# A change to a kernel

A Trainium2 kernel in raw Bass. Each change is traced through the code before it is run; then its result is given, and at the end why.

## The inputs

From the reference program:

~~~python
kernel_name = 'mk_adaln_d2_jaxref_r8_0219d5'
~~~

The reference program's inputs, by name, type and shape:

~~~text
L0_attn_x: float32 [8, 512, 128]
L0_attn_norm1_g: float32 [128]
L0_attn_norm1_b: float32 [128]
L0_attn_qkv_w: float32 [384, 128]
L0_attn_proj_w: float32 [128, 128]
L0_attn_proj_b: float32 [128]
L0_attn_norm2_g: float32 [128]
L0_attn_norm2_b: float32 [128]
L0_attn_fc1_w: float32 [512, 128]
L0_attn_fc1_b: float32 [512]
L0_attn_fc2_w: float32 [128, 512]
L0_attn_fc2_b: float32 [128]
L0_ffn_Wg: float32 [8, 128, 512]
L0_ffn_Wu: float32 [8, 128, 512]
L0_ffn_Wd: float32 [8, 512, 128]
L0_c: float32 [8, 128]
L0_wmod: float32 [128, 768]
L1_attn_Wqkv: float32 [128, 384]
L1_attn_Wout: float32 [128, 128]
L1_attn_head_scales: float32 [8]
L1_attn_head_dirs: float32 [8, 3]
L1_ffn_Wq: float32 [16, 64, 128]
L1_ffn_Wk: float32 [16, 64, 128]
L1_ffn_Wv: float32 [8, 64, 128]
L1_ffn_Ws: float32 [16, 8, 128]
L1_ffn_Wd: float32 [16, 8, 128]
L1_ffn_Wo: float32 [8, 128, 64]
L1_c: float32 [8, 128]
L1_wmod: float32 [128, 768]
~~~

## The kernel

This version passes the check below. Parts that the changes do not touch are left out, as marked.

~~~python
from contextlib import ExitStack
import concourse.bass as bass
from concourse import mybir
F32 = mybir.dt.float32
F32R = mybir.dt.float32r
BF16 = mybir.dt.bfloat16
ALU = mybir.AluOpType
ACT = mybir.ActivationFunctionType
X_AXIS = mybir.AxisListType.X
P = 128
NB = 8
T = 512
NT = T // P
H0, D0 = 16, 8
NJ = 4
NE = 8
H1, D1 = 8, 16
HS, DS = 16, 64
NP = HS // 2
VW = DS + 1
# ... lines 21 to 30 stand in the diff
BIG = 3.0e38
MASKED = -1.0e30
SA0, CA0, GA0, SB0, CB0, GB0, SA1, CA1, GA1, SB1, CB1, GB1 = range(12)
LNS = 6
N1, N2 = NT * H1, NT * HS
A1 = 7
E1 = A1 + N1 + 3
MARKS = {"load": 1, "attn0": 24, "moe_in": 3, "experts": NE * NJ, "attn1": E1 + 6, "gates": 13,
# ... lines 39 to 45 stand in the diff
    return n - by_vector(n, by_v)
def by_vector(n, by_v):
    return sum(m < n for m in by_v)
def head_steps():
    steps = [("queries", 0), ("queries", 1)]
    for m in range(N2):
# ... lines 52 to 83 stand in the diff
def weight(name, m):
    return HEAD1_SHARE if name == "attn1" and A1 < m <= E1 else FINISH_SHARE if name == "finish" else 1
def mark_of(k):
    return k + 1 if k < BEGIN else k + 1 - BEGIN if k < FINISH_AT else (k - FINISH_AT) // 2 + 1 if k < CLOSE_AT else k + 1 - CLOSE_AT
def step_of(k):
    return (*HEAD_STEPS[k], TURN[k]) if 0 <= k < len(HEAD_STEPS) else ("rest", 0, 0)
def build(nc, a, row_table, out):
    ctx = ExitStack()
    with ctx:
        def sb(name, shape, dt=F32):
            return ctx.enter_context(nc.sbuf_tensor(name, shape, dt))
        def sem(name, per=0):
            s = ctx.enter_context(nc.semaphore(name))
            return s, per
# ... lines 98 to 102 left out
        head_of16 = sb("head_of16", [P, H1])
# ... lines 104 to 114 left out
        Wd = sb("Wd", [P, 2, NJ, P])
        W1 = sb("W1", [P, 3 * P])
        Wout = sb("Wout", [P, P])
        WqT = sb("WqT", [P, HS * DS])
# ... lines 119 to 125 stand in the diff
        rows1b = sb("rows1b", [P, P])
        HQ = HS // NQ
        xin = sb("xin", [P, NT, P])
# ... lines 129 to 183 left out
        eq = part(1024, [2 * NT * HS, NE])
        cand = part(2048, [2 * NT * HS, NE])
        oh1 = part(3072, [2 * NT * HS, NE])
        oh2 = part(4096, [2 * NT * HS, NE])
        top = sb("top", [P, 2, 2 * NT * HS])
        pick = sb("pick", [P, 2 * NT * HS])
        sigd = sb("sigd", [P, 2, NT * HS])
# ... lines 191 to 197 stand in the diff
        keys = sb("keys", [P, HS, T], F32R)
        q_high = sb("q_high", [P, 3, HS // 2, P], F32R)
        q_low = sb("q_low", [P, 3, HS // 2, P], F32R)
# ... lines 201 to 214 stand in the diff
            return t[:, :].rearrange("p (i c) -> p i c", i=NT)
        def wait(eng, s, b, k):
            number, offset = b
# ... lines 218 to 223 stand in the diff
        const_v = sem("const_v")
        setup_pe = sem("setup_pe")
        setup_v = sem("setup_v")
# ... lines 227 to 229 left out
        rows1b_in = sem("rows1b_in", 16)
        table_out = sem("table_out")
        experts_in = [sem("experts_even", 48 * NE // 2), sem("experts_odd", 48 * NE // 2)]
# ... lines 233 to 258 left out
        fc1_ps = sem("fc1_ps", NJ)
        hid_r = sem("hid_r", NJ)
# ... lines 261 to 266 left out
        gu_g = sem("gu_g", NE * NJ)
        gu_u = sem("gu_u", NE * NJ)
        silu_r = sem("silu_r", NE * NJ)
        act_r = sem("act_r", NE * NJ)
        down_ps = sem("down_ps", NE * NJ)
# ... lines 272 to 300 left out
        masko_r = sem("masko_r", 1)
        pv_ps = sem("pv_ps", NT)
        pv_r = sem("pv_r", NT)
        vprod_r = sem("vprod_r", by_pool(NQ * NT, VALUES_V))
        vprod_v = sem("vprod_v", len(VALUES_V))
        vals_r = sem("vals_r", NQ * NT)
        k_ps = sem("k_ps", NP)
        kh_r = sem("kh_r", HS)
        ks_r = sem("ks_r", NP)
# ... lines 310 to 330 stand in the diff
        raw_qkv = part(0, [3, P])
        raw_proj = part(384, [P])
# ... lines 333 to 337 left out
        raw_wo = part(4096, [4, P])
# ... lines 339 to 360 left out
        turns = ([(raw_qkv[:, i, :], qkvT[:, i * P:(i + 1) * P]) for i in range(3)]
                 + [(raw_proj, projT[:, :])]
                 + [(raw_fc1[:, i, :], fc1T[:, i * P:(i + 1) * P]) for i in range(4)]
                 + [(raw_fc2[:, i, :], fc2T[:, i, :]) for i in range(4)]
# ... lines 365 to 371 stand in the diff
        def schedule(stages, work):
            running = {}
            def marks_of(parts):
                return [(name, b, m) for name, b, *some in parts for m in (some[0] if some else range(1, MARKS[name] + 1))]
# ... lines 376 to 394 left out
        def program(eng, stages):
            def of(names, b, offset=0):
                return [(name, (b, offset)) for name in names]
            def after_heads(b, offset=0):
                return [("finish", (b, offset)), ("values", (b, offset + 1), range(1, CLOSE_BEHIND + 1)), ("close", (b, offset)),
                        ("values", (b, offset + 1), range(CLOSE_BEHIND + 1, BEGIN_BEHIND + 1)), ("begin", (b, offset + 1)),
                        ("values", (b, offset + 1), range(BEGIN_BEHIND + 1, MARKS["values"] + 1))]
            schedule(stages, [(of(FRONT_A, 0), []), (of(("experts",), 0), []),
                              (of(FRONT_B, 0), []), (of(FRONT_A, 1) + of(("experts",), 1), of(("values", "begin"), 0))])
            second = eng.alloc_register("second")
            with eng.Fori(1, NB - 1) as b:
                schedule(stages, [(of(("heads",), b, -1), of(FRONT_B, b) + of(FRONT_A, b, 1))])
                eng.reg_mov(second, b)
                c = eng.snap(second, min_val=1, max_val=NB - 2)
                schedule(stages, [(of(("experts",), c, 1), after_heads(c, -1))])
            last = NB - 1
            schedule(stages, [(of(("heads",), last - 1), of(FRONT_B, last)),
                              (after_heads(last, -1), []), (of(("heads", "finish", "close"), last), [])])
        def queries_of(bank_k, odd):
            return bank_k[DS * odd:DS * odd + DS, :].rearrange("p (a t) -> p a t", a=4)
        def own_half(part, j, odd):
            return part[DS * odd:DS * odd + DS, j % 3, :, :].rearrange("p (a o) t -> p a o t", o=2)[:, :, odd, :]
        def other_half(part, j, odd):
            return part[DS - DS * odd:2 * DS - DS * odd, j % 3, :, :].rearrange("p (a o) t -> p a o t", o=2)[:, :, odd, :]
        def value_piece(n):
            i, q = n // NQ, n % NQ
# ... lines 421 to 431 stand in the diff
                             (3, a["L0_attn_norm2_b"]), (8, a["L0_attn_fc2_b"])):
                sp.dma_start(col_rows[row:row + 1, :], src.rearrange("(o p) -> o p", o=1)).then_inc(small_in[0], 16)
            sp.dma_start(col_rows[4:8, :], a["L0_attn_fc1_b"].rearrange("(j p) -> j p", p=P)).then_inc(small_in[0], 16)
            for i in range(NT):
                sp.dma_start(proj_b_row[:, i, :], a["L0_attn_proj_b"].rearrange("(o p) -> o p", o=1)).then_inc(small_in[0], 16)
            sp.dma_start(crow[0], a["L0_c"]).then_inc(small_in[0], 16)
            sp.dma_start(crow[1], a["L1_c"]).then_inc(small_in[0], 16)
            sp.dma_start(scales, a["L1_attn_head_scales"].rearrange("(o h) -> o h", o=1)).then_inc(small_in[0], 16)
            sp.wait_ge(const_g[0], 3)
            sp.dma_start(dirs.rearrange("o (h d) -> o h d", h=H1)[:, :, 0:3],
                         a["L1_attn_head_dirs"].rearrange("(o h) d -> o h d", o=1)).then_inc(small_in[0], 16)
            sp.dma_start(wmod[0], a["L0_wmod"]).then_inc(small_in[0], 16)
            sp.dma_start(wmod[1], a["L1_wmod"]).then_inc(small_in[0], 16)
            sp.wait_ge(setup_done[0], 1)
            sp.dma_start(row_table, rtab.rearrange("b m c -> b (m c)")).then_inc(table_out[0], 16)
            def expert(b, e):
                wait(sp, down_ps, b, NJ * (e - 1) if e >= 2 else 0)
                sp.dma_start(Wg[:, e % 2, :], a["L0_ffn_Wg"][e, :, :]).then_inc(experts_in[e % 2][0], 16)
                sp.dma_start(Wu[:, e % 2, :], a["L0_ffn_Wu"][e, :, :]).then_inc(experts_in[e % 2][0], 16)
                sp.dma_start(Wd[:, e % 2, :, :], a["L0_ffn_Wd"][e, :, :].rearrange("(j p) c -> p j c", p=P)).then_inc(experts_in[e % 2][0], 16)
            def experts(b):
# ... lines 453 to 456 left out
            def load(b):
                wait(sp, x3_r, b, 0)
                sp.dma_start(xin[:, :, :], a["L0_attn_x"][bass.ds(b[0] + b[1], 1), :, :].rearrange("o (i p) c -> p (o i) c", p=P)).then_inc(x_in[0], 16)
                if isinstance(b[0], int) and sum(b) == 0:
                    sp.wait_ge(table_out[0], 16)
                sp.dma_start(rows0[:, :, :].rearrange("p m c -> p (m c)"), row_table[bass.ds(b[0] + b[1], 1), 0:3 * P].to_broadcast([P, 3 * P])).then_inc(x_in[0], 16)
                wait(sp, WoutG_r, b, 0)
                sp.dma_start(rows1a[:, :], row_table[bass.ds(b[0] + b[1], 1), 3 * P:4 * P].to_broadcast([P, P])).then_inc(rows1a_in[0], 16)
                expert(b, 0)
# ... lines 466 to 481 stand in the diff
            g.memset(ident[:, :], 0.0)
            g.memset(dirs, 0.0)
# ... lines 484 to 486 left out
            g.memset(head_of16[:, :], 1.0)
# ... lines 488 to 493 left out
            g.memset(nmax[:, :], 0.0).then_inc(const_g[0], 3)
# ... lines 495 to 516 left out
            def attn0(b):
# ... lines 518 to 523 left out
                g.tensor_tensor(x2g, x2[:, :, :], rows0[:, 2:3, :].to_broadcast([P, NT, P]), ALU.mult).then_inc(x2g_r[0], 1)
                wait(g, x2g_r, b, 1)
                wait(g, x_in, b, 32)
                g.tensor_tensor(xg[:, :, :], x2g, xin[:, :, :], ALU.add).then_inc(xg_r[0], 1)
# ... lines 528 to 531 left out
            def attn1(b):
# ... lines 533 to 536 left out
                for h in range(H1 // 2, H1):
                    g.tensor_tensor(k1z[:, h, :], k1T, head_of16[:, h:h + 1].to_broadcast([P, T]), ALU.mult).then_inc(k1z_r[1][0], 1)
                wait(g, rows1a_in, b, 16)
                wait(g, out1_ps, b, 0)
                g.tensor_tensor(WoutG[:, :], Wout[:, :], rows1a[:, :], ALU.mult).then_inc(WoutG_r[0], 1)
# ... lines 542 to 544 left out
            def gates(b):
                yield 2
                for r in range(2):
                    wait(g, topk_v, b, 2 + 5 * r)
                    g.tensor_tensor(cand, eq, first_wins[:, :].unsqueeze(1).to_broadcast([P, 2 * NT * HS, NE]), ALU.mult).then_inc(topk_g[0], 1)
# ... lines 550 to 558 left out
                g.tensor_tensor(w1, o1h, sig[:, 0, :].unsqueeze(2).to_broadcast([P, half, NE]), ALU.mult).then_inc(mix_g[0], 1)
                g.tensor_tensor(w2, o2h, sig[:, 1, :].unsqueeze(2).to_broadcast([P, half, NE]), ALU.mult).then_inc(mix_g[0], 1)
                wait(g, mix_g, b, 2)
                g.tensor_tensor(mixf, w1, w2, ALU.add).then_inc(mix_g[0], 1)
# ... lines 563 to 569 stand in the diff
                        if n >= NPROD:
                            wait(g, vals_r, b, n - NPROD + 1)
# ... lines 572 to 601 stand in the diff
                for i in range(src_tiles):
                    last = pe.transpose(dst[:, i * P:(i + 1) * P], src(i), ident[:, :])
                return last
# ... lines 605 to 630 left out
            def ln_turn(b, n, dst):
                wait(pe, ln_n, b, n + 1)
                transposes(dst, lambda i: nrm[:, i, :]).then_inc(ln_T[0], 1)
# ... lines 634 to 690 left out
            def experts(b):
# ... lines 692 to 782 left out
            def values(b):
                wait(pe, pT_r, b, 0)
                wait(pe, oa_r, b, 0)
                for n in range(NQ * NT):
                    if n == 0:
                        for i in range(2):
                            pe.matmul((TB, OB)[i][:, :], hdT[:, i * P:(i + 1) * P], WvT[:, :], start=True, stop=True).then_inc(pv_ps[0], 1)
                    if n % NQ == 0 and n // NQ in (1, 2):
# ... lines 791 to 796 stand in the diff
                        if p < 2:
                            wait(pe, hdB_r, b, 1)
# ... lines 799 to 801 left out
                        pe.matmul((TB, OB)[p % 2][:, :], WkT[:, p * P:(p + 1) * P], hdB[:, :], start=True, stop=True).then_inc(k_ps[0], 1)
# ... lines 803 to 806 left out
            def heads(b):
                wait(pe, ks_r, b, NP)
                yield from steps(b, BEGIN, FINISH_AT)
            def finish(b):
                yield from steps(b, FINISH_AT, CLOSE_AT)
            def close(b):
                yield from steps(b, CLOSE_AT, len(HEAD_STEPS) + 1)
            def steps(b, first, end):
                for k in range(first, end):
# ... lines 816 to 824 stand in the diff
                        last.then_inc(s_ps[0], 1)
                    if kind == "head":
# ... lines 827 to 829 left out
                        if h2 == 0:
                            wait(pe, q_both, b, j + 1)
# ... lines 832 to 847 stand in the diff
                    kind, m, turn = step_of(k - 3)
                    if kind == "head":
                        i, h = m // HS, m % HS
                        if m == 0:
                            wait(pe, vals_r, b, NQ * NT)
                        if h % GROUP == 0 and m >= GROUP:
                            wait(pe, oa_r, b, m // GROUP)
# ... lines 855 to 865 left out
        def _(s):
# ... lines 867 to 873 left out
            s.dma_start(raw_wo.rearrange("p i (a d) -> p (i a) d", a=2), a["L1_ffn_Wo"].rearrange("e f d -> f e d")).then_inc(raw_in[0], 16)
# ... lines 875 to 882 left out
            def ln_out(b, n, dst, src, scale, bias):
                wait(s, ln_T, b, n)
                s.activation(dst, src, ACT.Identity, scale=scale, bias=bias).then_inc(ln_evac[0], 1)
            def attn0(b):
# ... lines 887 to 891 left out
                for k in range(2):
                    wait(s, emin_r, b, 2 + k)
                    s.activation(kexp[:, 2 * k:2 * k + 2, :], kmin[:, 2 * k:2 * k + 2, :], ACT.Exp).then_inc(eexp_r[0], 1)
                    s.activation(v0[:, 2 * k:2 * k + 2, 0:P], (F2, F3)[k][:, :].rearrange("p (i c) -> p i c", i=2)[:, :, P:2 * P], ACT.Copy).then_inc(v0_r[0], 1)
                yield 11
                wait(s, att0_T, b, 1)
                s.activation(attT[:, :], F1[:, :], ACT.Copy).then_inc(attT0_r[0], 1)
# ... lines 899 to 911 left out
            def experts(b):
# ... lines 913 to 919 left out
            def attn1(b):
# ... lines 921 to 924 left out
                s.activation(q1T[:, :], F0[:, :], ACT.Copy).then_inc(q1_r[0], 1)
                wait(s, qkv1_ps, b, 3)
                s.activation(v1[:, :, :, 0:D1], F3[:, :].rearrange("p (i h d) -> p i h d", i=NT, h=H1), ACT.Copy).then_inc(v1_r[0], 1)
                wait(s, k1_r, b, 1)
                for h in range(H1 // 2):
                    s.activation(k1z[:, h, :], k1T, ACT.Copy, scale=head_of16[:, h:h + 1]).then_inc(k1z_r[0][0], 1)
                yield A1
                for n in range(N1 + 2):
                    if n >= 2:
# ... lines 934 to 936 left out
                        s.activation(p1T[:, m % 2, 0:w], F3[:, 0:w], ACT.Copy).then_inc(p1T_r[0], 1)
# ... lines 938 to 946 left out
                s.activation(attT[:, :], F0[:, :], ACT.Copy).then_inc(attT1_r[0], 1)
# ... lines 948 to 962 left out
            def values(b):
                wait(s, vals_r, b, 0)
                for n in range(NQ * NT):
                    if n == 0 or n % NQ == NQ // 2:
                        for i in (0, 1) if n == 0 else (n // NQ + 1,) if 1 <= n // NQ < NT - 1 else ():
                            wait(s, pv_ps, b, i + 1)
                            if i >= 2:
                                wait(s, vals_r, b, NQ * (i - 1))
                            s.activation(pv[:, i % 2, :], (TB, OB, S0, S1)[i][:, :], ACT.Copy).then_inc(pv_r[0], 1)
                    if n % 4 == 3:
                        p = n // 4
                        wait(s, k_ps, b, p + 1)
                        for odd in range(2):
                            r = DS * odd
                            s.activation(keys[r:r + DS, 2 * p + odd, :], (TB, OB)[p % 2][r:r + DS, :], ACT.Copy).then_inc(kh_r[0], 1)
# ... lines 978 to 986 stand in the diff
                    yield n + 1
            def begin(b):
                yield from steps(b, 0, BEGIN)
            def heads(b):
                yield from steps(b, BEGIN, FINISH_AT)
            def finish(b):
                yield from steps(b, FINISH_AT, CLOSE_AT)
            def close(b):
                yield from steps(b, CLOSE_AT, len(HEAD_STEPS) + 1)
            def steps(b, first, end):
                for k in range(first, end):
                    kind, m, _ = step_of(k - 4)
# ... lines 999 to 1007 stand in the diff
                        s.activation(prT[:, m % 2, :], TB[:, :], ACT.Copy).then_inc(pT_r[0], 1)
                    kind, x, _ = step_of(k - 2)
                    if kind == "queries":
                        wait(s, ql_r, b, x + 1)
                        for part in (q_high, q_low):
                            for odd in range(2):
                                last = s.activation(other_half(part, x, odd), own_half(part, x, odd), ACT.Copy)
                        last.then_inc(q_both[0], 1)
                    kind, x, turn = step_of(k)
                    bank_k = (S0, S1)[turn % 2]
                    if kind == "queries":
                        wait(s, s_ps, b, turn)
                        for odd in range(2):
                            last = s.activation(own_half(q_high, x, odd), queries_of(bank_k, odd), ACT.Copy)
                        last.then_inc(s_out[0], 1)
                    if kind == "head":
                        wait(s, nmax_r, b, x + 1)
                        if x >= 2:
                            wait(s, p_T, b, x - 1)
# ... lines 1027 to 1037 stand in the diff
                     "values": values, "begin": begin,
                        "heads": heads, "finish": finish, "close": close})
        @block.vector
        def _(v):
# ... lines 1042 to 1045 left out
            v.tensor_tensor(sdirs.rearrange("o (h d) -> o h d", h=H1), dirs.rearrange("o (h d) -> o h d", h=H1),
                            scales.unsqueeze(2).to_broadcast([1, H1, D1]), ALU.mult).then_inc(const_v[0], 3)
# ... lines 1048 to 1052 left out
            for l in range(2):
                last = v.tensor_tensor(csil[l], crow[l], crec[l], ALU.mult)
            last.then_inc(const_v[0], 2)
            for n in range((NTURN + 3) // 4):
                part = turns[4 * n:4 * n + 4]
                v.wait_ge(setup_pe[0], n + 1)
                for i, (_, dst) in enumerate(part):
# ... lines 1060 to 1065 stand in the diff
            n = (NTURN + 3) // 4
            v.wait_ge(setup_pe[0], n + 1)
            v.tensor_copy(stage[:, 6, 0:2 * NB], bank[2][:, 0:2 * NB])
            v.tensor_copy(cols[:, :], bank[2][:, 2 * NB:2 * NB + 9])
            v.wait_ge(const_g[0], 12)
            v.tensor_tensor(bias_m, bank[3][:, 0:P], block16, ALU.mult).then_inc(setup_v[0], 1)
            v.wait_ge(setup_v[0], n + 1)
            v.scalar_tensor_tensor(out=bias_m, in0=ident[:, :], scalar=D1 ** -0.5, in1=bias_m, op0=ALU.mult, op1=ALU.add).then_inc(setup_v[0], 1)
# ... lines 1074 to 1077 left out
            def floor_gate(g, s, w, k):
                v.tensor_scalar(s, g, 0.0, 2.0, ALU.is_ge, ALU.mult).then_inc(setup_v[0], 1)
                v.wait_ge(setup_v[0], k + 1)
                v.tensor_scalar(s, s, -1.0, None, ALU.add).then_inc(setup_v[0], 1)
                v.wait_ge(setup_v[0], k + 2)
                v.tensor_tensor(w, g, s, ALU.mult).then_inc(setup_v[0], 1)
# ... lines 1084 to 1086 left out
                v.tensor_tensor(g, w, s, ALU.mult).then_inc(setup_v[0], 1)
# ... lines 1088 to 1103 left out
            def stats_of(b, n, src):
# ... lines 1105 to 1113 left out
                v.tensor_scalar(vareps[:, :], mv[:, :, 1], EPS_LN, None, ALU.add).then_inc(ln_eps[0], 1)
# ... lines 1115 to 1191 left out
            def experts(b):
# ... lines 1193 to 1199 left out
            def attn1(b):
# ... lines 1201 to 1214 left out
                for n in range(N1 + 3):
# ... lines 1216 to 1219 left out
                    if n < N1:
# ... lines 1221 to 1224 left out
                        v.tensor_reduce(nmax1[:, n % 2:n % 2 + 1], (F0, F2)[n % 2][:, 0:w], X_AXIS, ALU.max, negate=True).then_inc(nmax1_r[0], 1)
# ... lines 1226 to 1229 left out
                v.reciprocal(rden1[:, :, :], o1[:, :, :, D1]).then_inc(rden1_r[0], 1)
                wait(v, rden1_r, b, 1)
                v.tensor_tensor(att[:, :, :].rearrange("p i (h d) -> p i h d", h=H1), o1[:, :, :, 0:D1],
                                rden1[:, :, :].unsqueeze(3).to_broadcast([P, NT, H1, D1]), ALU.mult).then_inc(att1_r[0], 1)
# ... lines 1234 to 1236 left out
                v.tensor_tensor(x5[:, :, :], tiles(F2), x4[:, :, :], ALU.add).then_inc(x5_r[0], 1)
# ... lines 1238 to 1242 left out
            def gates(b):
# ... lines 1244 to 1249 left out
                v.tensor_reduce(top[:, 0, :], g, X_AXIS, ALU.max).then_inc(topk_v[0], 1)
                for r in range(2):
# ... lines 1252 to 1259 left out
                    v.tensor_reduce(pick[:, :], cand, X_AXIS, ALU.max).then_inc(topk_v[0], 1)
# ... lines 1261 to 1264 left out
                    if r == 0:
                        wait(v, topk_v, b, 4)
                        v.scalar_tensor_tensor(out=g, in0=oh1, scalar=-BIG, in1=g, op0=ALU.mult, op1=ALU.add).then_inc(topk_v[0], 1)
                        yield 6
                        wait(v, topk_v, b, 5)
                        v.tensor_reduce(top[:, 1, :], g, X_AXIS, ALU.max).then_inc(topk_v[0], 1)
                        yield 7
                wait(v, sig_e, b, 1)
                v.tensor_scalar(sigd[:, :, :], sigd[:, :, :], 1.0, None, ALU.add).then_inc(sig_v[0], 1)
                wait(v, sig_v, b, 1)
# ... lines 1275 to 1286 stand in the diff
                        if n >= NPROD:
                            wait(v, vals_r, b, n - NPROD + 1)
                        v.tensor_tensor(*value_piece(n), ALU.mult).then_inc(vprod_v[0], 1)
                    if n >= 1:
                        m = n - 1
                        i, q = m // NQ, m % NQ
                        if m not in values_v(b):
                            wait(v, vprod_r, b, by_pool(m + 1, values_v(b)))
                        else:
                            wait(v, vprod_v, b, by_vector(m + 1, values_v(b)))
                        v.tensor_reduce(vals[:, i, HQ * q:HQ * q + HQ, 0:DS], prod[:, m % NPROD, :].rearrange("p (h d e) -> p h d e", h=HQ, e=NE), X_AXIS, ALU.add).then_inc(vals_r[0], 1)
                    if n % 4 == 3:
                        p = n // 4
                        for odd in range(2):
                            r = DS * odd
                            wait(v, kh_r, b, 2 * p + odd + 1)
                            last = v.tensor_tensor(keys[DS - r:2 * DS - r, 2 * p + odd, :], (TB, OB)[p % 2][r:r + DS, :], keys[r:r + DS, 2 * p + odd, :], ALU.subtract)
                        last.then_inc(ks_r[0], 1)
                    yield n + 1
# ... lines 1306 to 1312 stand in the diff
                yield from steps(b, FINISH_AT, CLOSE_AT)
# ... lines 1314 to 1358 stand in the diff
                     "values": values, "begin": begin,
                        "heads": heads, "finish": finish, "close": close})
NAMES = ['L0_attn_x', 'L0_attn_norm1_g', 'L0_attn_norm1_b', 'L0_attn_qkv_w', 'L0_attn_proj_w', 'L0_attn_proj_b',
# ... lines 1362 to 1365 left out
def kernel(**inputs):
    import numpy as _np
# ... lines 1368 to 1374 stand in the diff
        arrays[f"in_{name}"] = x
        aps[name] = nc.dram_tensor(f"in_{name}", x.shape, _mybir.dt.from_np(x.dtype), kind="ExternalInput").ap()
    out = nc.dram_tensor("out_0", (NB, T, P), F32, kind="ExternalOutput").ap()
    row_table = nc.dram_tensor("row_table", (NB, 5 * P), F32, kind="Internal").ap()
# ... lines 1379 to 1381 left out
~~~

## The check

Each version is built for the chip and then run in the instruction-level simulator with its race detector on. The run must end, and the outputs must be finite and agree with the reference within bounds. A version can fail by a data race, a semaphore race, a deadlock, NaN or inf, wrong values, a read of memory that it has not written, or a refusal by the build. The simulator fills memory that was never written with NaN and refuses most reads of bytes that still belong to an earlier tile. The race detector takes semaphore waits and drains, with what follows from them, as order. Queue order serves between TensorE's matmuls and transposes, except in the row-tile case below; on another engine it does not order a compute instruction's write after an earlier compute instruction's read, whatever the distance. It also counts as data races, when nothing orders them, two engines on one PSUM bank and 32-partition quadrant, reads included; two matmuls from different row tiles of one tiling mode into one bank and quadrant; and two Pool instructions in which different Q7 cores both read or both write the same 16 partitions, the cores being counted from each operand's start partition. A wait on an engine's compute instruction covers its earlier compute instructions. Most reads of SBUF or PSUM bytes last written under another tensor's name are refused, padding included.

## Change 1, to the kernel above

~~~diff
--- before.py
+++ after.py
@@ -21,10 +21,13 @@
 NQ = 8
 GROUP = 4
 NG = HS // GROUP
+TG = 8
+OGN = P // TG
+HALF = OGN // 2
 QUERIES_AT = (8, 11)
-PIECES_AT = 5
-PIECES_BY = 2
-MIXED_AT = 20
+MIXED_AT = (9, 10)
+RESULT_AT = 12
+BUILD_BEFORE = 4
 HEAD1_SHARE, FINISH_SHARE = 0.35, 1.6
 NPROD = 3
 EPS_LN, EPS_ATTN = 1e-5, 1e-6
@@ -39,7 +42,6 @@
          "values": NQ * NT + 1}
 VALUES_V = [n for n in range(NQ * NT) if n % 4 == 3]
 LAST_VALUES_V = [n for n in range(NQ * NT) if n % 2]
-OUTPUTS_V = [n for n in range(NQ * NT) if n // NQ == NT - 1 and n % 2]
 def values_v(b):
     return LAST_VALUES_V if isinstance(b[0], int) and sum(b) == NB - 1 else VALUES_V
 def by_pool(n, by_v):
@@ -52,32 +54,24 @@
         i, h = m // HS, m % HS
         if i < NT - 1 and h in QUERIES_AT:
             steps.append(("queries", 2 * (i + 1) + QUERIES_AT.index(h)))
-        if m >= HS + MIXED_AT and (m - MIXED_AT) % HS == 0:
-            steps.append(("mixed", (m - MIXED_AT) // HS - 1))
-        if m >= HS + MIXED_AT + 2 and (m - MIXED_AT - 2) % HS == 0:
-            steps.append(("result", (m - MIXED_AT - 2) // HS - 1))
+        if i >= 1 and h in MIXED_AT:
+            steps.append(("mixed", 2 * (i - 1) + MIXED_AT.index(h)))
+        if i >= 1 and h == RESULT_AT:
+            steps.append(("result", i - 1))
         steps.append(("head", m))
-    last = len(steps) - 1
-    steps += [("rest", 0)] * 4 + [("mixed", NT - 2), ("rest", 0), ("result", NT - 2)] + [("rest", 0)] * 6
-    steps += [("mixed", NT - 1), ("rest", 0), ("result", NT - 1)]
-    at = {step: k for k, step in enumerate(steps)}
-    pieces = {}
-    for n in range(NQ * NT):
-        i, q = n // NQ, n % NQ
-        m = (i + 1) * HS + PIECES_AT + PIECES_BY * q
-        if i == NT - 1:
-            k = last + 6 + q
-        else:
-            k = at["head", m] if m < N2 else last + m - N2 + 1
-        pieces[k] = n
-    return steps, pieces, last + 1
-HEAD_STEPS, PIECE_AT, FINISH_AT = head_steps()
-PIECE_STEP = {n: k for k, n in PIECE_AT.items()}
+    end = len(steps)
+    steps += [("rest", 0)] * 6 + [("mixed", 2 * (NT - 1)), ("mixed", 2 * NT - 1), ("rest", 0), ("result", NT - 1)]
+    return steps, end
+HEAD_STEPS, FINISH_AT = head_steps()
+STEP_AT = {step: k for k, step in enumerate(HEAD_STEPS) if step[0] != "rest"}
 TURN = [sum(kind != "rest" for kind, _ in HEAD_STEPS[:k + 1]) for k in range(len(HEAD_STEPS))]
 NTURNS = TURN[-1]
+COPIED = [sum(kind not in ("rest", "result") for kind, _ in HEAD_STEPS[:k + 1]) for k in range(len(HEAD_STEPS))]
+NCOPIED = COPIED[-1]
+BUILD_AT = {STEP_AT["mixed", 2 * i] - BUILD_BEFORE: i for i in range(NT)}
 MARKS["begin"] = BEGIN = 2
 MARKS["heads"] = FINISH_AT - BEGIN
-CLOSE_AT = HEAD_STEPS.index(("mixed", NT - 1))
+CLOSE_AT = STEP_AT["mixed", 2 * (NT - 1)]
 MARKS["finish"] = (CLOSE_AT - FINISH_AT + 1) // 2
 MARKS["close"] = len(HEAD_STEPS) + 1 - CLOSE_AT
 CLOSE_BEHIND, BEGIN_BEHIND = 4, 28
@@ -119,7 +113,8 @@
         WkT = sb("WkT", [P, HS * DS])
         WvT = sb("WvT", [P, NE * DS])
         gatesT = sb("gatesT", [P, 2 * P])
-        WoT = sb("WoT", [P, NJ, P])
+        WoT = sb("WoT", [DS, NE, P])
+        WoG = sb("WoG", [DS, NE, P])
         mod = sb("mod", [P, NB, 12])
         rows0 = sb("rows0", [P, 3, P])
         rows1a = sb("rows1a", [P, P])
@@ -191,7 +186,7 @@
         sig = sb("sig", [P, 2, NT * HS])
         mixv = sb("mixv", [P, NT, HS, NE])
         masko = sb("masko", [P, NT, HS, NE])
-        maskB = sb("maskB", [P, NT, HS, NE])
+        maskR = sb("maskR", [P, NT * OGN, NE])
         pv = sb("pv", [P, 2, NE * DS])
         prod = sb("prod", [P, NPROD, HS * NE * DS // NQ])
         vals = sb("vals", [P, NT, HS, VW])
@@ -201,14 +196,15 @@
         nmax = sb("nmax", [P, 2])
         pr = sb("pr", [P, 2, T])
         prT = sb("prT", [P, 2, T])
-        oa = sb("oa", [P, 2, HS, VW])
-        rden = sb("rden", [P, 2, HS])
-        coef = sb("coef", [P, 2, HS, NE])
-        ym = sb("ym", [P, NE * DS])
-        ymT = sb("ymT", [P, NJ, P])
-        resc = sb("resc", [P, P])
-        resg = sb("resg", [P, P])
+        oa = sb("oa", [P, HS, VW])
+        rden = sb("rden", [P, HS])
+        on = sb("on", [P, HS, DS])
+        onR = sb("onR", [P, OGN, DS])
+        spread = sb("spread", [P, OGN, NE * TG])
+        ymT = sb("ymT", [DS, NE, P])
         xout = sb("xout", [P, NT, P])
+        mask_rows = nc.dram_tensor("mask_rows", (NT * P, HS * NE), F32, kind="Internal").ap()
+        out_rows = nc.dram_tensor("out_rows", (NT, P, HS * DS), F32, kind="Internal").ap()
         bank = [ctx.enter_context(nc.psum_tensor(f"bank{i}", [P, T], F32)) for i in range(8)]
         F0, F1, F2, F3, S0, S1, TB, OB = bank
         def tiles(t):
@@ -218,6 +214,17 @@
             k += offset * s[1]
             if not (isinstance(number, int) and number * s[1] + k <= 0):
                 eng.wait_ge(s[0], number * s[1] + k)
+        def wait_both(eng, b, s, k, s2, k2):
+            number, offset = b
+            k += offset * s[1]
+            k2 += offset * s2[1]
+            if isinstance(number, int):
+                wait(eng, s, (number, 0), k)
+                wait(eng, s2, (number, 0), k2)
+            else:
+                value, value2 = eng.snap(number * s[1] + k), eng.snap(number * s2[1] + k2)
+                eng.wait_ge(s[0], value)
+                eng.wait_ge(s2[0], value2)
         small_in = sem("small_in")
         raw_in = sem("raw_in")
         const_g = sem("const_g")
@@ -310,21 +317,22 @@
         ql_r = sem("ql_r", 2 * NT)
         q_both = sem("q_both", 2 * NT)
         s_ps = sem("s_ps", NTURNS)
-        s_out = sem("s_out", NTURNS)
+        s_out = sem("s_out", NCOPIED)
         nmax_r = sem("nmax_r", N2)
         p_T = sem("p_T", N2)
         pT_r = sem("pT_r", N2)
         hdB_r = sem("hdB_r", 1)
-        maskB_r = sem("maskB_r", 1)
+        mask_out = sem("mask_out", 16)
+        mask_in = sem("mask_in", 16)
+        spread_r = sem("spread_r", NT)
         xcopy_r = sem("xcopy_r", 1)
         o_ps = sem("o_ps", NT * NG)
         oa_r = sem("oa_r", NT * NG)
         rden_r = sem("rden_r", NT)
-        coef_r = sem("coef_r", NT)
-        oprod_r = sem("oprod_r", by_pool(NQ * NT, OUTPUTS_V))
-        oprod_v = sem("oprod_v", len(OUTPUTS_V))
-        ym_r = sem("ym_r", NQ * NT)
-        resg_r = sem("resg_r", NT)
+        on_r = sem("on_r", NT)
+        on_out = sem("on_out", 16 * NT)
+        onR_in = sem("onR_in", 16 * NT)
+        WoG_r = sem("WoG_r", 1)
         xout_r = sem("xout_r", NT)
         stored = sem("stored", 16)
         block = ctx.enter_context(nc.Block())
@@ -365,7 +373,7 @@
                  + [(raw_wq[:, i, :], WqT[:, i * P:(i + 1) * P]) for i in range(8)]
                  + [(raw_wk[:, i, :], WkT[:, i * P:(i + 1) * P]) for i in range(8)]
                  + [(raw_wv[:, i, :], WvT[:, i * P:(i + 1) * P]) for i in range(4)]
-                 + [(raw_wo[:, i, :], WoT[:, i, :]) for i in range(4)]
+                 + [(raw_wo[:, i, :], WoT[:, 2 * i:2 * i + 2, :]) for i in range(4)]
                  + [(raw_gates[:, i, :], gatesT[:, i * P:(i + 1) * P]) for i in range(2)]
                  + [(wq1, wq1T)])
         NTURN = len(turns)
@@ -421,11 +429,6 @@
             return (prod[:, n % NPROD, :].rearrange("p (h d e) -> p h d e", h=HQ, e=NE),
                     pv[:, i % 2, :].rearrange("p (e d) -> p d e", e=NE).unsqueeze(1).to_broadcast([P, HQ, DS, NE]),
                     mixv[:, i, HQ * q:HQ * q + HQ, :].unsqueeze(2).to_broadcast([P, HQ, DS, NE]))
-        def output_piece(n):
-            i, q = n // NQ, n % NQ
-            return (prod[:, n % NPROD, :].rearrange("p (d h) -> p d h", h=HS),
-                    oa[:, i % 2, :, 0:DS].rearrange("p h d -> p d h"),
-                    coef[:, i % 2, :, q].unsqueeze(1).to_broadcast([P, DS, HS]))
         @block.sync
         def _(sp):
             for row, src in ((0, a["L0_attn_norm1_g"]), (1, a["L0_attn_norm1_b"]), (2, a["L0_attn_norm2_g"]),
@@ -466,16 +469,33 @@
                 expert(b, 1)
                 yield 1
             def values(b):
+                wait_both(sp, b, masko_r, 1, mask_in, 0)
+                sp.dma_start(mask_rows.rearrange("(i p) c -> p i c", p=P), masko[:, :, :, :].rearrange("p i h e -> p i (h e)")).then_inc(mask_out[0], 16)
+                wait_both(sp, b, mask_out, 16, spread_r, 0)
+                sp.dma_start(maskR[:, :, :], mask_rows.rearrange("(n t) (h e) -> (t h) n e", t=TG, e=NE)).then_inc(mask_in[0], 16)
                 yield NQ * NT // 2
-                wait(sp, xout_r, b, 0)
+                wait(sp, WoG_r, b, 0)
                 sp.dma_start(rows1b[:, :], row_table[bass.ds(b[0] + b[1], 1), 4 * P:5 * P].to_broadcast([P, P])).then_inc(rows1b_in[0], 16)
                 yield MARKS["values"]
+            def head_rows(b, i):
+                wait_both(sp, b, on_r, i + 1, onR_in, 16 * i)
+                sp.dma_start(out_rows[i, :, :], on[:, :, :].rearrange("p h d -> p (h d)")).then_inc(on_out[0], 16)
+                wait_both(sp, b, on_out, 16 * (i + 1), s_ps, TURN[STEP_AT["mixed", 2 * i - 1]] if i else 0)
+                sp.dma_start(onR[:, :, :], out_rows[i, :, :].rearrange("(g t) (h d) -> (t h) g d", t=TG, d=DS)).then_inc(onR_in[0], 16)
+            def heads(b):
+                for i in range(NT - 1):
+                    yield mark_of(STEP_AT["head", HS * i + HS - 1] + 4)
+                    head_rows(b, i)
+                yield MARKS["heads"]
+            def finish(b):
+                yield MARKS["finish"]
+                head_rows(b, NT - 1)
             def close(b):
                 yield MARKS["close"] - 1
                 wait(sp, xout_r, b, NT)
                 sp.dma_start(out[bass.ds(b[0] + b[1], 1), :, :].rearrange("o (i p) c -> p (o i) c", p=P), xout[:, :, :]).then_inc(stored[0], 16)
                 yield MARKS["close"]
-            program(sp, {"load": load, "experts": experts, "values": values, "close": close})
+            program(sp, {"load": load, "experts": experts, "values": values, "heads": heads, "finish": finish, "close": close})
             sp.wait_ge(stored[0], 16 * NB)
         @block.gpsimd
         def _(g):
@@ -563,7 +583,6 @@
                 yield MARKS["gates"]
             def values(b):
                 wait(g, mix_g, b, 3)
-                wait(g, ym_r, b, 0)
                 for n in range(NQ * NT):
                     if n not in values_v(b):
                         wait(g, pv_r, b, n // NQ + 1)
@@ -572,30 +591,12 @@
                         g.tensor_tensor(*value_piece(n), ALU.mult).then_inc(vprod_r[0], 1)
                     yield n + 1
             def heads(b):
-                wait(g, vals_r, b, NQ * NT)
-                wait(g, maskB_r, b, 1)
-                yield from mixing(b, BEGIN, FINISH_AT)
-            def finish(b):
-                yield from mixing(b, FINISH_AT, CLOSE_AT)
-            def mixing(b, first, end):
-                for i in range(NT):
-                    if not first <= PIECE_STEP[NQ * (i + 1) - 1]:
-                        continue
-                    if first <= PIECE_STEP[NQ * i] < end:
-                        yield mark_of(PIECE_STEP[NQ * i] - 3)
-                        wait(g, rden_r, b, i + 1)
-                        g.tensor_tensor(coef[:, i % 2, :, :], maskB[:, i, :, :], rden[:, i % 2, :].unsqueeze(2).to_broadcast([P, HS, NE]), ALU.mult).then_inc(coef_r[0], 1)
-                        wait(g, coef_r, b, i + 1)
-                    for q in range(NQ):
-                        n = NQ * i + q
-                        if first <= PIECE_STEP[n] < end:
-                            if n not in OUTPUTS_V:
-                                if n >= NPROD:
-                                    wait(g, ym_r, b, n - NPROD + 1)
-                                g.tensor_tensor(*output_piece(n), ALU.mult).then_inc(oprod_r[0], 1)
-                            yield mark_of(max(PIECE_STEP[n] - 2, first))
+                wait(g, rows1b_in, b, 16)
+                wait(g, s_ps, b, 0)
+                g.tensor_tensor(WoG[:, :, :], WoT[:, :, :], rows1b[0:DS, :].unsqueeze(1).to_broadcast([DS, NE, P]), ALU.mult).then_inc(WoG_r[0], 1)
+                yield MARKS["heads"]
             program(g, {"attn0": attn0, "moe_in": moe_in, "attn1": attn1, "gates": gates, "values": values,
-                        "heads": heads, "finish": finish})
+                        "heads": heads})
         @block.tensor
         def _(pe):
             def transposes(dst, src, src_tiles=NT):
@@ -791,6 +792,7 @@
                         i = n // NQ + 1
                         if i == 2:
                             wait(pe, s_out, b, 0)
+                            wait(pe, xout_r, b, 0)
                         pe.matmul((S0, S1)[i % 2][:, :], hdT[:, i * P:(i + 1) * P], WvT[:, :], start=True, stop=True).then_inc(pv_ps[0], 1)
                     if n % 4 == 2:
                         p = n // 4
@@ -816,9 +818,14 @@
                     kind, x, turn = step_of(k)
                     bank_k = (S0, S1)[turn % 2]
                     if kind != "rest" and turn > 2:
-                        wait(pe, s_out, b, turn - 2)
-                        if HEAD_STEPS[TURN.index(turn - 2)][0] == "queries":
-                            wait(pe, ql_r, b, HEAD_STEPS[TURN.index(turn - 2)][1] + 1)
+                        before = TURN.index(turn - 2)
+                        what, y = HEAD_STEPS[before]
+                        if what == "result":
+                            wait(pe, xout_r, b, y + 1)
+                        else:
+                            wait(pe, s_out, b, COPIED[before])
+                        if what == "queries":
+                            wait(pe, ql_r, b, y + 1)
                     if kind == "queries":
                         for p in range(4):
                             last = pe.matmul(bank_k[:, p * P:(p + 1) * P], WqT[:, (4 * (x % 2) + p) * P:(4 * (x % 2) + p + 1) * P], hdB[:, (x // 2) * P:(x // 2 + 1) * P], start=True, stop=True)
@@ -832,16 +839,21 @@
                         pe.matmul(bank_k[:, :], q_high[:, j % 3, h2, :], keys[:, h, :], start=True, stop=False)
                         pe.matmul(bank_k[:, :], q_low[:, j % 3, h2, :], keys[:, h, :], start=False, stop=True).then_inc(s_ps[0], 1)
                     if kind == "mixed":
-                        wait(pe, ym_r, b, NQ * (x + 1))
-                        transposes(bank_k, lambda j: ym[:, j * P:(j + 1) * P]).then_inc(s_ps[0], 1)
+                        wait(pe, onR_in, b, 16 * (x // 2 + 1))
+                        wait(pe, spread_r, b, x // 2 + 1)
+                        for g in range(HALF):
+                            n = HALF * (x % 2) + g
+                            last = pe.matmul(bank_k[0:DS, g * NE * TG:(g + 1) * NE * TG], onR[:, n, :], spread[:, n, :], start=True, stop=True)
+                        last.then_inc(s_ps[0], 1)
                     if kind == "result":
-                        wait(pe, s_out, b, TURN[HEAD_STEPS.index(("mixed", x))])
-                        for j in range(NJ):
-                            last = pe.matmul(bank_k[:, 0:P], ymT[:, j, :], WoT[:, j, :], start=(j == 0), stop=(j == NJ - 1))
+                        wait(pe, s_out, b, COPIED[STEP_AT["mixed", 2 * x + 1]])
+                        wait(pe, WoG_r, b, 1)
+                        for e in range(NE):
+                            last = pe.matmul(bank_k[:, 0:P], ymT[:, e, :], WoG[:, e, :], start=(e == 0), stop=(e == NE - 1))
                         last.then_inc(s_ps[0], 1)
                     kind, m, turn = step_of(k - 2)
                     if kind == "head":
-                        wait(pe, s_out, b, turn)
+                        wait(pe, s_out, b, COPIED[k - 2])
                         if m >= 1:
                             wait(pe, pT_r, b, m)
                         transposes(TB, lambda j: pr[:, m % 2, j * P:(j + 1) * P]).then_inc(p_T[0], 1)
@@ -978,9 +990,6 @@
                     if n == 0:
                         wait(s, ql_r, b, 0)
                         s.activation(hdB[:, :], hdT[:, :], ACT.Copy).then_inc(hdB_r[0], 1)
-                        wait(s, coef_r, b, 0)
-                        wait(s, masko_r, b, 1)
-                        s.activation(maskB[:, :, :, :].rearrange("p i h e -> p (i h e)"), masko[:, :, :, :].rearrange("p i h e -> p (i h e)"), ACT.Copy).then_inc(maskB_r[0], 1)
                     if n == NQ * NT // 2:
                         wait(s, stored, b, 0)
                         s.activation(xout[:, :, :], x5[:, :, :], ACT.Copy).then_inc(xcopy_r[0], 1)
@@ -999,9 +1008,9 @@
                     if kind == "head" and m % GROUP == GROUP - 1:
                         c, i = m // GROUP, m // HS
                         wait(s, o_ps, b, c + 1)
-                        if c % NG == 0 and i >= 2:
-                            wait(s, ym_r, b, NQ * (i - 1))
-                        s.activation(oa[:, i % 2, GROUP * (c % NG):GROUP * (c % NG + 1), :].rearrange("p h d -> p (h d)"), OB[:, 0:GROUP * VW], ACT.Copy).then_inc(oa_r[0], 1)
+                        if c % NG == 0:
+                            wait(s, on_r, b, i)
+                        s.activation(oa[:, GROUP * (c % NG):GROUP * (c % NG + 1), :].rearrange("p h d -> p (h d)"), OB[:, 0:GROUP * VW], ACT.Copy).then_inc(oa_r[0], 1)
                     kind, m, _ = step_of(k - 2)
                     if kind == "head":
                         wait(s, p_T, b, m + 1)
@@ -1027,11 +1036,11 @@
                         s.activation(pr[:, x % 2, :], bank_k[:, :], ACT.Exp, bias=nmax[:, x % 2:x % 2 + 1]).then_inc(s_out[0], 1)
                     if kind == "mixed":
                         wait(s, s_ps, b, turn)
-                        s.activation(ymT[:, :, :].rearrange("p j t -> p (j t)"), bank_k[:, :], ACT.Copy).then_inc(s_out[0], 1)
-                    if kind == "result":
-                        wait(s, s_ps, b, turn)
-                        wait(s, xout_r, b, x)
-                        s.activation(resc[:, :], bank_k[:, 0:P], ACT.Copy).then_inc(s_out[0], 1)
+                        if x % 2 == 0:
+                            wait(s, xout_r, b, x // 2)
+                        to = ymT[:, :, P // 2 * (x % 2):P // 2 * (x % 2 + 1)].rearrange("d e (g t) -> d g e t", t=TG)
+                        of = bank_k[0:DS, :].rearrange("d (g e t) -> d g e t", g=HALF, e=NE)
+                        s.activation(to, of, ACT.Copy).then_inc(s_out[0], 1)
                     if k + 1 == end or mark_of(k + 1) > mark_of(k):
                         yield mark_of(k)
             program(s, {"attn0": attn0, "moe_in": moe_in, "experts": experts, "attn1": attn1, "gates": gates,
@@ -1060,6 +1069,9 @@
                     src = bank[n % 2][:, i * P:(i + 1) * P]
                     if 12 <= 4 * n + i < 20:
                         last = v.tensor_scalar(dst, src, DS ** -0.5, None, ALU.mult)
+                    elif 32 <= 4 * n + i < 36:
+                        for odd in range(2):
+                            last = v.tensor_copy(dst[:, odd, :], src[DS * odd:DS * odd + DS, :])
                     else:
                         last = v.tensor_copy(dst, src)
                 last.then_inc(setup_v[0], 1)
@@ -1275,12 +1287,12 @@
                 v.reciprocal(sig[:, :, :], sigd[:, :, :]).then_inc(sig_v[0], 1)
                 yield 12
                 wait(v, topk_v, b, 9)
-                wait(v, maskB_r, b, 0)
+                wait(v, mask_out, b, 0)
                 v.tensor_tensor(masko[:, :, :, :].rearrange("p i h e -> p (i h) e"), oh1[:, half:n, :], oh2[:, half:n, :], ALU.add).then_inc(masko_r[0], 1)
                 yield MARKS["gates"]
             def values(b):
                 wait(v, mix_g, b, 3)
-                wait(v, ym_r, b, 0)
+                wait(v, oa_r, b, 0)
                 for n in range(NQ * NT + 1):
                     if n in values_v(b):
                         wait(v, pv_r, b, n // NQ + 1)
@@ -1306,7 +1318,6 @@
             def begin(b):
                 yield from steps(b, 0, BEGIN)
             def heads(b):
-                wait(v, rows1b_in, b, 16)
                 wait(v, xcopy_r, b, 1)
                 yield from steps(b, BEGIN, FINISH_AT)
             def finish(b):
@@ -1314,45 +1325,38 @@
             def close(b):
                 yield from steps(b, CLOSE_AT, len(HEAD_STEPS) + 1)
             def steps(b, first, end):
-                def piece(n):
-                    if n not in OUTPUTS_V:
-                        wait(v, oprod_r, b, by_pool(n + 1, OUTPUTS_V))
-                    else:
-                        if n >= NPROD:
-                            wait(v, ym_r, b, n - NPROD + 1)
-                        v.tensor_tensor(*output_piece(n), ALU.mult).then_inc(oprod_v[0], 1)
-                        wait(v, oprod_v, b, by_vector(n + 1, OUTPUTS_V))
-                    if n % NQ == 0:
-                        wait(v, s_ps, b, TURN[HEAD_STEPS.index(("mixed", n // NQ - 1))] if n else 0)
-                    v.tensor_reduce(ym[:, (n % NQ) * DS:(n % NQ + 1) * DS], prod[:, n % NPROD, :].rearrange("p (d h) -> p d h", h=HS), X_AXIS, ALU.add).then_inc(ym_r[0], 1)
-                def out_tile(i):
-                    wait(v, s_out, b, TURN[HEAD_STEPS.index(("result", i))])
-                    v.tensor_tensor(resg[:, :], resc[:, :], rows1b[:, :], ALU.mult).then_inc(resg_r[0], 1)
-                    wait(v, resg_r, b, i + 1)
-                    v.tensor_tensor(xout[:, i, :], resg[:, :], xout[:, i, :], ALU.add).then_inc(xout_r[0], 1)
                 for k in range(first, end):
+                    kind, m, _ = step_of(k - 1)
+                    if kind == "result":
+                        wait(v, s_ps, b, TURN[k - 1])
+                        v.tensor_tensor(xout[:, m, :], (S0, S1)[TURN[k - 1] % 2][:, 0:P], xout[:, m, :], ALU.add).then_inc(xout_r[0], 1)
+                    kind, m, turn = step_of(k)
+                    if kind == "head":
+                        wait(v, s_ps, b, turn)
+                        if m >= 2:
+                            wait(v, s_out, b, COPIED[STEP_AT["head", m - 2]])
+                        v.tensor_reduce(nmax[:, m % 2:m % 2 + 1], (S0, S1)[turn % 2][:, :], X_AXIS, ALU.max, negate=True).then_inc(nmax_r[0], 1)
+                    kind, m, turn = step_of(k - 1)
+                    if kind == "queries":
+                        wait(v, s_out, b, COPIED[k - 1])
+                        for odd in range(2):
+                            last = v.tensor_tensor(own_half(q_low, m, odd), queries_of((S0, S1)[turn % 2], odd), own_half(q_high, m, odd), ALU.subtract)
+                        last.then_inc(ql_r[0], 1)
                     kind, m, _ = step_of(k - 4)
                     if kind == "head" and m % HS == HS - 1:
                         i = m // HS
                         wait(v, oa_r, b, NG * (i + 1))
-                        v.reciprocal(rden[:, i % 2, :], oa[:, i % 2, :, DS]).then_inc(rden_r[0], 1)
-                    kind, m, _ = step_of(k - 1)
-                    if kind == "result":
-                        out_tile(m)
-                    kind, m, turn = step_of(k)
-                    if kind == "head":
-                        wait(v, s_ps, b, turn)
-                        if m >= 2:
-                            wait(v, s_out, b, TURN[HEAD_STEPS.index(("head", m - 2))])
-                        v.tensor_reduce(nmax[:, m % 2:m % 2 + 1], (S0, S1)[turn % 2][:, :], X_AXIS, ALU.max, negate=True).then_inc(nmax_r[0], 1)
-                    kind, m, turn = step_of(k - 1)
-                    if kind == "queries":
-                        wait(v, s_out, b, turn)
-                        for odd in range(2):
-                            last = v.tensor_tensor(own_half(q_low, m, odd), queries_of((S0, S1)[turn % 2], odd), own_half(q_high, m, odd), ALU.subtract)
-                        last.then_inc(ql_r[0], 1)
-                    if k in PIECE_AT:
-                        piece(PIECE_AT[k])
+                        v.reciprocal(rden[:, :], oa[:, :, DS]).then_inc(rden_r[0], 1)
+                        wait(v, rden_r, b, i + 1)
+                        wait(v, on_out, b, 16 * i)
+                        v.tensor_tensor(on[:, :, :], oa[:, :, 0:DS], rden[:, :].unsqueeze(2).to_broadcast([P, HS, DS]), ALU.mult).then_inc(on_r[0], 1)
+                    if k in BUILD_AT:
+                        i = BUILD_AT[k]
+                        wait(v, mask_in, b, 16)
+                        wait(v, s_ps, b, TURN[STEP_AT["mixed", 2 * i - 1]] if i else 0)
+                        v.tensor_tensor(spread[:, :, :].rearrange("p g (e t) -> p (g e) t", t=TG),
+                                        maskR[:, OGN * i:OGN * i + OGN, :].rearrange("p g e -> p (g e)").unsqueeze(2).to_broadcast([P, OGN * NE, TG]),
+                                        head_of16[:, :].unsqueeze(1).to_broadcast([P, OGN * NE, TG]), ALU.mult).then_inc(spread_r[0], 1)
                     if k + 1 == end or mark_of(k + 1) > mark_of(k):
                         yield mark_of(k)
             program(v, {"attn0": attn0, "moe_in": moe_in, "experts": experts, "attn1": attn1, "gates": gates,
@@ -1368,7 +1372,7 @@
     import concourse.bacc as _bacc
     from concourse import mybir as _mybir
     from concourse.bass_utils import run_bass_kernel_spmd as _run
-    nc = _bacc.Bacc("TRN2", target_bir_lowering=False, num_devices=1)
+    nc = _bacc.Bacc("TRN2", target_bir_lowering=False, num_devices=1, dynamic_dma_scratch_size=1024)
     arrays, aps = {}, {}
     for name in NAMES:
         x = _np.ascontiguousarray(inputs[name])
~~~

### Trace

1. Hunks in order.
- Constants and step list: TG=8, OGN=16, HALF=8; `mixed` becomes two turns per tile; pieces removed; COPIED, NCOPIED, STEP_AT and BUILD_AT are new.
- Tensors: WoT and WoG [64,8,128], maskR, single-slot oa/rden, on, onR, spread, ymT [64,8,128]; DRAM mask_rows and out_rows; maskB, coef, ym, resc and resg go.
- `wait_both`; `s_out` per NCOPIED; new semaphores mask_out, mask_in, spread_r, on_r, on_out, onR_in, WoG_r.
- Sync: mask round trip, `head_rows`, `heads` and `finish`. Pool: WoG replaces mixing. PE: mixed and result matmuls, an xout_r wait in `values`. ScalarE: no maskB copy, new ymT copy. Vector: Wo split, `on`, spread, direct xout add.
- DMA scratch is set to 1024.

2. Space per partition. Growth: WoT 2048, WoG 4096, ymT 2048, and on, onR, spread 12288, in all 20480. Shrinkage: oa 4160, rden 64, coef 1024, ym 2048, resc and resg 1024, in all 8320; maskB and maskR cancel. The net is +12160, against 15 KiB returned from the 16 KiB carveout that the Trainium skill's SBUF page gives. Every printed DMA is issued by Sync or ScalarE, so no printed line needs the Pool ring.

3. Step list. Turns per batch are 64 heads + 8 queries + 8 mixed + 4 results = 84. For i>=1 the order is h=9 mixed 2(i-1), h=10 mixed 2(i-1)+1, h=12 result. The tail is six rests, mixed 6, mixed 7, rest, result 3; CLOSE_AT = FINISH_AT+6 and finish has 3 marks. `TURN.index(turn - 2)` finds the non-rest step, because rests only repeat a count after it.

4. Is the algebra kept? Partition p of onR is t*16+h: in out_rows the t step is 1024 and the h step 64, so `(t h)` merges. In mask_rows the steps are 128 and 8, which merge too. head_of16 is used as a mask of 16-partition heads, so its column equals t. The mixed matmul (K=128, M=64, N=64) gives [d, (e t')], with mask and token selected; eight groups fill 512 columns. Each has `start=True` on disjoint columns and accumulates nothing, so clearing the bank's bits does no harm. ScalarE permutes (g e t) into ymT[d,e,token], three free dims on each side. The result contracts d over 64 rows for eight experts into 128 columns, which matches Wo times the gate row.

5. Wo load: 3+1+4+4=12, then 8 gives 20, 8 gives 28, 4 gives 32, so Wo is turns 32..35. Rows 64*odd..+64 of the transpose are expert 2i+odd and go to WoT[:,2i+odd,:] from partition 0. All eight experts are written.

6. Bank reuse on S0/S1. ScalarE no longer reads a result, so could PE overwrite it early? `wait(pe, xout_r, b, y + 1)` holds turn+2. Vector adds at step k-1 from `(S0, S1)[TURN[k - 1] % 2]`, the bank PE used. Across batches, `values` waits both s_out and xout_r before reusing S0. That wait is at n=8, while close of the old batch starts after four values marks, so it can be met. The add has one PSUM input.

7. s_out counts. ScalarE increments for queries, head and mixed only; COPIED excludes rest and result. The nmax, transpose, query and result waits all use COPIED. NCOPIED is 80 and offsets multiply by it: consistent.

8. Pool's removed `wait(g, ym_r, b, 0)`: prod slots 0..2 are written at n=0,1,2 without a vals_r wait. Do the old batch's reduces still read them? Pool waits pv_r, whose ScalarE copy follows `wait(s, vals_r, b, 0)`, that is, all 32 old reduces. This is ordered.

9. Removed `wait(g, vals_r, b, NQ * NT)`: Pool's next mixv write in gates follows a topk_v wait. That Vector instruction comes after Vector's own value pieces and after reduces that waited for Pool's pieces, so both sets of mixv reads are covered.

10. vals is rewritten after `wait(v, oa_r, b, 0)`, which implies the old PV matmuls ended. Single-slot oa: ScalarE's first group of tile i waits on_r count i, and `on` was the last reader of oa.

11. on/onR trips. Tile 0: Vector waits on_out at the old batch's total and writes `on`; Sync waits on_r 1, stores, waits on_out 16 and s_ps of the old batch, then loads onR. Tile 2: the reload waits s_ps of mixed 3, the last reader of tile 1. Out_rows[i] is overwritten only after onR_in covers the previous batch's load. The DMA page makes the completion semaphore the order between dependent DMAs; each pair has it. PE waits 16*(x//2+1).

12. mask path: masko waits mask_out; mask_rows waits mask_in; maskR waits mask_out 16 and old spread_r. The last spread build is at FINISH_AT+2, inside finish and before the new `values`. Spread tile i waits mixed 2i-1.

13. WoG: Pool waits rows1b_in 16 and all old s_ps turns, the last of them the result that read WoG. PE waits WoG_r 1 before a result. Sync rewrites rows1b after WoG_r. ymT: even mixed waits xout_r x//2, which follows the old result's matmuls.

14. Cycle check. Vector produces `on` at head 15's step +4; PE needs onR about nine heads later. Sync's `heads` yields that step's mark first, then issues. Vector's oa wait follows nmax of the same step, so ScalarE's Exp is not starved.

15. Sync's `finish` yields `MARKS["finish"]` and only then calls `head_rows(b, NT - 1)`. Does the scheduler resume it? Every other printed generator ends on a yield; if this one were not resumed, PE's mixed 6 would wait for onR_in 64 for ever. The deciding lines of `schedule` are left out, so no failure follows from the printed text.

16. Weighing. No printed line leaves an unordered access, an unwritten read or a wrong count. The riskiest new access is the repeated overwrite of onR; `TURN[STEP_AT["mixed", 2 * i - 1]]` in `head_rows` closes it. The remaining risk is a hang through step 15. The forecast is a pass.

Verdict before the run: it passes the check (chance of passing: 64 in 100).

### Result

The version deadlocked.

~~~text
DeadlockException: Deadlock detected!
simulate(): machine quiescent with 6 timeline(s) still parked — deadlock:
  Core 0: ACT waits for PE, PE waits for SP, SP waits for DVE, DVE waits for ACT.
  The program has branches, so an instruction said to be still to come may never run.
  Core 0: ACT is stuck at I-8338 (RegisterAlu, just before kernel.py:1043): s_ps (Sem193) is 81 and must be >= 82. PE I-1856 (Matmult, kernel.py:840) adds 1 on each pass of its loop, and PE is stuck in that loop at I-3910; 249 more instructions would add to it.
  Core 0: PE is stuck at I-3910 (EventSemaphore, just before kernel.py:846): onR_in (Sem208) is 48 and must be >= 64. SP I-171 (DMACopy, kernel.py:484) adds 16 on each pass of its loop, and SP is stuck in that loop at I-12825; 8 more instructions would add to it.
  Core 0: SP is stuck at I-12825 (FusedRegOps, just before kernel.py:496): xout_r (Sem210) is 3 and must be >= 4. DVE I-11017 (TensorTensor, kernel.py:1332) adds 1 on each pass of its loop, and DVE is stuck in that loop at I-11600; 11 more instructions would add to it.
  Core 0: DVE is stuck at I-11600 (EventSemaphore, just before kernel.py:1210): silu_r (Sem149) is 71 and must be >= 72. ACT I-8270 (Activation, kernel.py:929) adds 1 on each pass of its loop, and ACT is stuck in that loop at I-8338; 31 more instructions would add to it.
  Core 0: PL is stuck at I-632 (TensorTensor, kernel.py:591): vals_r (Sem187) is 35 and must be >= 36. DVE I-11560 (TensorReduce, kernel.py:1309) adds 1 on each pass of its loop, and DVE is stuck in that loop at I-11600; 63 more instructions would add to it.
~~~

## Trying a fix

Step 15 of the trace already found this fault. SP waits at the output store in `close` for xout_r 4 (it is 3), while PE's mixed 6 waits for onR_in 64 at 48. Tile 3's call `head_rows(b, NT - 1)` follows the only yield of `finish`. A repair must emit it before the final mark.

~~~diff
--- before.py
+++ after.py
@@ -489,6 +489,7 @@
                 yield MARKS["heads"]
             def finish(b):
+                yield MARKS["finish"] - 1
+                head_rows(b, NT - 1)
                 yield MARKS["finish"]
-                head_rows(b, NT - 1)
             def close(b):
                 yield MARKS["close"] - 1
~~~

The form is that of SP's `close`: two marks pass, the third emits the trip, then the last mark is yielded. Vector writes `on` for tile 3 at FINISH_AT + 3, which is mark 2, and PE's mixed 6 stands in `close`, so the trip lies between them and onR_in can reach 64. No count or space changes. The risks are a circular wait between this trip and SP's expert loads, whose placing is left out, and a race that the early stop hid. A pass is likely. Chance of passing: 85 in 100.

The patched version passed the check.

The run confirms that a final mark behind `head_rows(b, NT - 1)` cures the fault: tile 3's store and reload are now emitted, and the simulator found no race or circular wait afterwards; it was not run on a chip. The patch adds no wait beyond those already in `head_rows` and gives up no part of the change. The printed code shows no other place with the slip.

## Why change 1 failed

The rule is that a stage generator's work must stand before the yield of its last mark: `marks_of` asks only for `range(1, MARKS[name] + 1)`, and the run bears out that nothing resumes a generator after that. Before the change Sync had no `finish` stage, and its printed generators ended on a yield. A chip would hang too (not run): the Trainium skill's page on debugging hangs lists unsatisfiable semaphore waits as a cause.

The trace in hindsight. Step 15 quoted the right line and named the wait that would hang. It then dropped the finding because the deciding lines of `schedule` were not printed, and step 16 forecast a pass.

Printed lines pointed the other way. `marks_of` enumerates marks only up to `MARKS[name]`. `steps` emits its work and then yields, with a final yield at `k + 1 == end`. Sync's `close`, unchanged context in the same hunk, yields `MARKS["close"] - 1`, issues its DMA, then yields `MARKS["close"]`, and the patched version takes that form.

Step 14 looked at the emission order only for `heads`, where another yield follows each call, and did not carry it to tile 3. Its nine heads hold when counted from head 15. Counted from the step that makes `on` of tile 0, which is that of head 19, mixed 0 comes seven steps later, with heads 20 to 24 and one query turn between.

The byte total in step 2 and the 84 turns and 80 copies in steps 3 and 7 recount correctly.

To carry over. When a change adds a stage generator whose yields are marks for a scheduler, check that every instruction is emitted before the yield of its last mark. Count the emitted producers against the largest semaphore value any consumer waits for.
